# A change to a kernel

A Trainium2 kernel in Tile. Each change is traced through the code before it is run; then its result is given, and at the end why.

## The inputs

From the reference program:

~~~python
kernel_name = 'mk_gnn_resnorm_d2_gnn_r8_e5a633'
~~~

The reference program's inputs, by name, type and shape:

~~~text
x: float32 [6250, 256]
src: int32 [100000]
dst: int32 [100000]
L0_gnn_weight: float32 [512, 256]
L0_gnn_bias: float32 [256]
L1_gnn_W_gc: float32 [256, 256]
L1_gnn_b_gc: float32 [256]
L1_gnn_W_res: float32 [256, 256]
L1_gnn_b_res: float32 [256]
L1_gnn_Wg: float32 [256, 64]
L1_gnn_bg: float32 [64]
L1_gnn_w1: float32 [64, 256, 512]
L1_gnn_b1: float32 [64, 512]
L1_gnn_w2: float32 [64, 512, 256]
L1_gnn_b2: float32 [64, 256]
L1_gnn_gamma: float32 [256]
L1_gnn_beta: float32 [256]
~~~

## The kernel

This version passes the check below. Parts that the changes do not touch are left out, as marked.

~~~python
from contextlib import ExitStack
import concourse.bass as bass
import concourse.tile as tile
from concourse import mybir
from concourse.bass import ds
from concourse.masks import make_identity
from concourse._compat import with_exitstack
F32 = mybir.dt.float32
F16 = mybir.dt.float16
BF16 = mybir.dt.bfloat16
I32 = mybir.dt.int32
AF = mybir.ActivationFunctionType
OP = mybir.AluOpType
AX = mybir.AxisListType
PSUM = bass.MemoryType.PSUM
DRAM = bass.MemoryType.DRAM
P = 128
N = 6250
D = 256
E = 100000
# ... lines 21 to 24 left out
NT = (N + P - 1) // P
NCH = (E + P - 1) // P
ETAIL = E - (NCH - 1) * P
NPAD = NT * P
ACH, DCH = 200, 264
DENSE, EDGE, MORE = 448, 384, 368
ND = (EDGE + MORE + P - 1) // P
# ... lines 32 to 41 left out
OHB = 4
RBUF = (4, 6)
SECOND = {"x1": 2, "pT": 1, "t2": 2, "pB": 1, "pC": 1}
DX = D + NEXP
LAYER = {"xw": 3, "xb": 3, "po": 2, "o": 5, "rv": 2, "h3": 2}
# ... lines 47 to 50 left out
def edge_groups(c0, c1, width, most):
    groups = []
    while c0 < c1:
        g = 1
        while g < min(most, c1 - c0):
            e0, e1 = c0 * P, (c0 + g + 1) * P
            per = E * E / (2.0 * N * e1)
            if N * (e1 / E) ** 2 - N * (e0 / E) ** 2 + 1 + 5 * (e1 - e0) ** 0.5 / per > width:
                break
            g += 1
        groups.append((c0, g))
        c0 += g
# ... lines 63 to 69 stand in the diff
        e = c0 * P
        low.append(N * (e / E) ** 2 - 2.0 * N * e / E ** 2 * 5 * (e * (1 - e / E)) ** 0.5)
    last = []
    for t in range(NT):
        j = len(GGRP) - 1
        while j > 0 and low[j] >= (t + 1) * P:
            j -= 1
        last.append(j)
    need = [max([0] + [(t + 1) * P for t in range(NT) if last[t] < j]) for j in range(len(GGRP))]
    return last, need
TLAST, GNEED = tile_groups()
# ... lines 81 to 89 stand in the diff
            due = sorted((q for q in self.queue if q[0] <= self.now), key=lambda q: q[:2])
            if not due:
                return
            self.queue.remove(due[0])
            due[0][2]()
    def drain(self):
        while self.queue:
            self.advance()
class Track:
    def __init__(self, items, begin, end):
        self.items, self.n, self.done, self.begin, self.end = iter(items), len(items), 0, begin, end
    def at(self, step):
        due = self.n if step >= self.end else self.n * max(0, step + 1 - self.begin) // (self.end - self.begin)
        while self.done < due:
# ... lines 104 to 128 left out
):
    nc = tc.nc
    def inclusive_sums(pool, start, n, tag):
        cur, step = start, 1
        while step < n:
# ... lines 134 to 138 left out
    def ceil_div_p(pool, res, v, shape, tag):
        i = pool.tile(shape, I32, name=f"{tag}_i")
        nc.vector.tensor_scalar(i, v, float(P - 1), None, op0=OP.add)
# ... lines 142 to 164 left out
    gp = gpctx.enter_context(tc.tile_pool(name="gp", bufs=1, side="right"))
    acc = gp.tile([P, 2, NACC], F32, name="acc")
    deg = gp.tile([P, NT], F32, name="deg")
# ... lines 168 to 172 left out
    with ExitStack() as gctx:
# ... lines 174 to 180 left out
        ep1 = ep1ctx.enter_context(tc.tile_pool(name="ep1", bufs=1))
# ... lines 182 to 211 left out
        nothing = ep1.tile([P, 512], F32, name="nothing")
# ... lines 213 to 221 left out
        with tc.tile_pool(name="pl", bufs=1) as pl, tc.tile_pool(name="pps", bufs=1, space=PSUM) as pps:
# ... lines 223 to 241 left out
            first = pl.tile([P, NCH], F32, name="first")
            nc.vector.tensor_copy(first.rearrange("p (k c) -> p k c", k=2), pfirst[:, :, :half])
            base = pl.tile([P, NCH], F32, name="base")
            late = pl.tile([P, DCH], F32, name="late")
            groups = [(c0, c0, g) for c0, g in DGRP] + [(c0, c0, g) for c0, g in GGRP]
            runs = []
            for i, (c0, col, g) in enumerate(groups):
                if runs and runs[-1][3] == g and i not in (len(DGRP), 0):
                    runs[-1][4] += 1
                else:
                    runs.append([i, c0, col, g, 1])
            gbase = pl.tile([P, ng], F32, name="gbase")
            of_gathered = [r for r in runs if r[0] >= len(DGRP)]
            of_counted = [r for r in runs if r[0] < len(DGRP)]
# ... lines 256 to 265 left out
            nc.vector.tensor_sub(rel[:, DCH:], dst_f[:, DCH:], base[:, DCH:])
# ... lines 267 to 269 left out
            wins = slice(len(DGRP), ng)
            nc.vector.tensor_copy(base_i[:, wins], gbase[0:1, wins])
            nc.vector.tensor_scalar(wdst[:, wins], gbase[:, wins], iota_p, None, op0=OP.add)
# ... lines 273 to 276 left out
            nc.vector.memset(near[:, NG:], OUTSIDE)
            nc.vector.tensor_copy(near[:, :NG], rel[:, DCH:])
# ... lines 279 to 281 left out
            least = pl.tile([P, len(DGRP)], F32, name="least")
            for k, (a, b, lo_, hi_) in enumerate(((0, len(AGRP), 0, DENSE), (len(AGRP), len(DGRP), EDGE, EDGE + MORE))):
                v = least[:, a:b]
                nc.vector.tensor_scalar(v, gbase[:, a:b], float(-lo_), 0.0, op0=OP.add, op1=OP.max)
                nc.vector.tensor_scalar_min(v, v, float(hi_ - lo_ - DWIN))
                nc.vector.tensor_copy(base_i[:, a:b], least[0:1, a:b])
                nc.vector.scalar_tensor_tensor(v, v, float(lo_), gbase[:, a:b], op0=OP.add, op1=OP.not_equal)
            nc.vector.tensor_reduce(bad[:, 2:3], least, AX.X, OP.max)
            nc.vector.tensor_tensor(late, dst_f[:, :DCH], first[:, 1 : DCH + 1], op=OP.is_gt)
            nc.vector.tensor_reduce(bad[:, 3:4], late, AX.X, OP.max)
            nc.vector.tensor_sub(rel[:, :DCH], dst_f[:, :DCH], base[:, :DCH])
            out_w = pl.tile([P, NCH], F32, name="out_w")
            nc.vector.tensor_scalar(out_w[:, :DCH], rel[:, :DCH], float(DWIN), None, op0=OP.is_ge)
            nc.vector.tensor_scalar(out_w[:, DCH:], rel[:, DCH:], float(P), None, op0=OP.is_ge)
            nc.vector.scalar_tensor_tensor(out_w, rel, 0.0, out_w, op0=OP.is_lt, op1=OP.add)
            real = pl.tile([P, 1], F32, name="real")
            nc.vector.tensor_scalar(real, iota_p, float(ETAIL), None, op0=OP.is_lt)
            nc.vector.tensor_mul(out_w[:, NCH - 1 :], out_w[:, NCH - 1 :], real)
            nc.vector.tensor_reduce(bad[:, 0:1], out_w, AX.X, OP.max)
            nc.vector.tensor_tensor(need, gbase[:, len(DGRP) :], need, op=OP.is_lt)
            nc.vector.tensor_reduce(bad[:, 1:2], need, AX.X, OP.max)
            nc.vector.tensor_reduce(doubt, bad, AX.X, OP.max)
            hi_i = pl.tile([P, NCH], I32, name="hi_i")
            nc.vector.tensor_single_scalar(hi_i, src_i, 7, op=OP.arith_shift_right)
            nc.vector.memset(hi[:, NCH:], OUTSIDE)
            nc.vector.memset(lo[:, NCH:], 0.0)
            nc.vector.tensor_copy(hi[:, :NCH], hi_i)
            lo_i = pl.tile([P, NCH], I32, name="lo_i")
            nc.vector.tensor_single_scalar(lo_i, src_i, P - 1, op=OP.bitwise_and)
            nc.vector.tensor_copy(lo[:, :NCH], lo_i)
            nc.vector.scalar_tensor_tensor(rel[:, :DCH], hi_i[:, :DCH], float(DWIN), rel[:, :DCH],
                                           op0=OP.mult, op1=OP.add)
            nc.vector.tensor_scalar(real, real, -OUTSIDE, OUTSIDE, op0=OP.mult, op1=OP.add)
            nc.vector.tensor_add(hi[:, NCH - 1 : NCH], hi[:, NCH - 1 : NCH], real)
        cv = core.rearrange("(p r) d -> p r d", p=P)
        fills = [cv[:, r0 : r0 + 14, :] for r0 in range(0, 2 * NT, 14)]
        ordered = {mybir.EngineType.PE, mybir.EngineType.DVE, mybir.EngineType.Activation, mybir.EngineType.SP}
        trips = []
# ... lines 320 to 326 stand in the diff
                if turned is not None:
                    turned()
            def add():
# ... lines 330 to 337 stand in the diff
            return oh
        def dense_product(steps, psd, parts, side, windows):
            pd = {(h, w): psd.tile([P, b - a], F32, name=f"pd{h}{w}") for h in range(2) for w, (_, a, b, _) in enumerate(windows)}
            nxt = []
            def one(t, half):
                while half == 0 and len(nxt) < 3 and t + len(nxt) < NT:
                    nxt.append(parts(t + len(nxt)))
# ... lines 345 to 352 left out
            def add():
# ... lines 354 to 357 left out
            return [lambda t=t, k=k: one(t, k) for t in range(NT) for k in range(2)] + [lambda: steps.after(1, add)]
# ... lines 359 to 362 left out
        def any_order(table, counts):
            with ExitStack() as c:
                wk = c.enter_context(tc.tile_pool(name="wkx", bufs=2))
                ps = c.enter_context(tc.tile_pool(name="psx", bufs=2, space=PSUM))
                with tc.For_i(0, trips[0], 1) as ch:
# ... lines 368 to 385 left out
                    for w0_ in range(0, NPAD, P):
                        tw = wk.tile([P, 1], F32, name="tw")
                        nc.vector.tensor_scalar(tw, to, float(-w0_), None, op0=OP.add)
                        oh = wk.tile([P, P], F32, name="ohx")
                        nc.vector.tensor_scalar(oh, iota_row, tw, None, op0=OP.is_equal)
                        px = ps.tile([P, 2, P], F32, name="px")
# ... lines 392 to 395 left out
                        if counts:
                            pc = ps.tile([P, NT], F32, name="pc")
                            nc.tensor.matmul(pc[:, 0:1], oh, ones[:, 0:1], start=True, stop=True)
                            a = deg[:, w0_ // P : w0_ // P + 1]
                            nc.vector.tensor_add(a, a, pc[:, 0:1])
        xtv = x_t.rearrange("(k p) n -> p k n", p=P)
        x3v = x3_rows.rearrange("n s c -> n (s c)")
        h3v = h3_rows.rearrange("n h s c -> n (h s c)")
        def held(free, name):
# ... lines 405 to 411 stand in the diff
            yield 2
            yield from held(free, "xb")
# ... lines 414 to 419 stand in the diff
                nc.tensor.matmul(po, agg(k), w0[:, 2 + k, :], start=(k == 0), stop=(k == 1))
            yield 2
            if used is not None:
                used()
            yield from held(free, "o")
            o = wk.tile([P, D], F32, name="o", bufs=LAYER["o"])
            nc.vector.scalar_tensor_tensor(o, po, rdeg, xw, op0=OP.mult, op1=OP.add)
            free["xw"] += 1
            free["po"] += 1
# ... lines 429 to 436 left out
            nc.vector.reciprocal(ss, ss)
            nc.vector.scalar_tensor_tensor(o, o, ss, xb, op0=OP.mult, op1=OP.add)
            free["xb"] += 1
# ... lines 440 to 446 left out
            nc.vector.reciprocal(sd, sd)
# ... lines 448 to 450 left out
            nc.sync.dma_start(x1_rows[row, :], o)
            yield from held(free, "h3")
# ... lines 453 to 455 left out
            nc.scalar.activation(part[0], ov, AF.Copy, scale=rsq_out)
            yield 2
            yield from held(free, "rv")
            rv = wk.tile([P, 2, P], F32, name="rv", bufs=LAYER["rv"])
            nc.vector.scalar_tensor_tensor(rv, ov, rsq_out, part[0], op0=OP.mult, op1=OP.subtract)
            free["o"] += 1
            yield 1
            nc.scalar.copy(part[1], rv)
            yield 1
            nc.vector.tensor_sub(part[2], rv, part[1])
            free["rv"] += 1
            yield 1
            nc.sync.dma_start(h3v[row, :], h3.rearrange("p h s c -> p (h s c)"))
            free["h3"] += 1
        def staged(steps, gen):
            def go():
                wait = next(gen, None)
                if wait is not None:
                    steps.after(wait, go)
            go()
        with ExitStack() as c:
            wk = c.enter_context(tc.tile_pool(name="wkg", bufs=2))
            ps1 = c.enter_context(tc.tile_pool(name="ps1", bufs=1, space=PSUM))
            ps2 = c.enter_context(tc.tile_pool(name="ps2", bufs=2, space=PSUM))
            nbuf, xgrp = 9, 0
            while GGRP[xgrp][0] - DCH < FIRST:
                xgrp += 1
            xch = GGRP[xgrp][0]
            bufs = []
            rsq_out = wk.tile([P, NT], F32, name="rsq_out", bufs=1)
            rdegs = wk.tile([P, NT], F32, name="rdegs", bufs=1)
            ohp = None
            steps = Steps()
            complete = [-1]
            free = dict(LAYER)
            def edge_rows(pool, ch, dt):
                oh = pool.tile([P, P], dt, name="oh")
                r = rel[:, ch : ch + 1]
                if dt == F32 and ch % 2 and ch - DCH > 12:
                    nc.vector.tensor_scalar(oh, iota_row, r, None, op0=OP.is_equal)
                else:
                    nc.scalar.activation(oh, iota_row, AF.Abs, bias=r, scale=-1.0)
                    nc.scalar.activation(oh, oh, AF.Relu, bias=ones[:, 0:1], scale=-1.0)
# ... lines 499 to 504 stand in the diff
                    ohw = wk.tile([P, P], F32, name="ohw", bufs=2)
                    nc.vector.tensor_scalar(ohw, iota_row, wlo[:, j : j + 1], None, op0=OP.is_equal)
# ... lines 507 to 517 stand in the diff
                def more_rows(ch):
                    if ch >= NCH:
                        return
                    i = ch - DCH
                    if ch < xch:
                        ready.append(edge_rows(ohf, ch, F32))
                    else:
                        if i % OHB == 0 or near_now[0] is None:
                            near_now[0] = near4(ohp, i - i % OHB)
                        ready.append(near_now[0][:, :, i % OHB])
                near_now = [None]
                with tc.tile_pool(name="stf", bufs=1, side="right") as stf, \
                        tc.tile_pool(name="ohf", bufs=6, side="right") as ohf:
# ... lines 531 to 533 left out
                    for i in range(ahead):
                        more_rows(DCH + i)
                    for g_, (c0, g) in enumerate(GGRP[:xgrp]):
                        po = ps2.tile([P, D + 1], F32, name="po")
                        for ch in range(c0, c0 + g):
# ... lines 539 to 542 left out
                            nc.tensor.matmul(po, ready.pop(0), r, start=(ch == c0), stop=(ch == c0 + g - 1))
                            if ch == c0 + g - 1:
                                group_end(g_, po)
                            yield ch - DCH
                for i in range(ahead):
                    more_rows(xch + i)
                for g_, (c0, g) in enumerate(GGRP):
                    if g_ < xgrp:
                        continue
                    po = ps2.tile([P, D + 1], F32, name="po")
                    for ch in range(c0, c0 + g):
# ... lines 554 to 556 left out
                        oh = ready.pop(0)
                        for s in (2, 0, 1) if ch == c0 else (0, 1, 2):
                            w = D + (s == 2)
                            nc.tensor.matmul(po[:, :w], oh, r[:, s * D : s * D + w], start=(ch == c0 and s == 2),
                                             stop=(ch == c0 + g - 1 and s == 2))
                        if ch == c0 + g - 1:
                            group_end(g_, po)
                        yield ch - DCH
            def three(wx, t0):
# ... lines 566 to 572 left out
                nc.scalar.copy(x3[:, :n, 0, :], v)
# ... lines 574 to 576 left out
                nc.scalar.copy(x3[:, :n, 1, :], v)
# ... lines 578 to 581 left out
            def own(wx, psx, t):
                row = slice(t * P, (t + 1) * P)
                tt = wx.tile([P, 2, P], F32, name="tt")
                nc.sync.dma_start(tt, xtv[:, :, row])
                yield 4
                po = psx.tile([P, D], F32, name="px")
                for k in range(2):
                    nc.tensor.matmul(po, tt[:, k, :], w0[:, k, :], start=(k == 0), stop=(k == 1))
                yield 2
                xw = wx.tile([P, D], F32, name="xwo")
                nc.scalar.copy(xw, po)
                yield 2
                nc.sync.dma_start(xw_rows[row, :], xw)
# ... lines 595 to 608 left out
            def counts(ohc, psa):
                where = {}
                for j, (c0, g) in enumerate(DGRP):
# ... lines 612 to 614 left out
                def prepare(ch):
                    if ch >= DCH:
# ... lines 617 to 622 left out
                def add(j, pa):
# ... lines 624 to 628 left out
                    nc.scalar.copy(adj[:, :, ds(b + 1, DWIN - 1)], pa[:, :, 1:])
                def one(ch):
                    for k in range(0, 3) if ch == 0 else (2,):
                        prepare(ch + k)
                    j, first, last = where[ch]
# ... lines 634 to 636 left out
                    nc.tensor.matmul(pa[0].rearrange("p t w -> p (t w)"), low, places.pop(ch), start=first, stop=last)
                    by_source(low, high)
                    if last:
                        steps.after(2, lambda pa=pa[0]: add(j, pa))
                return [lambda ch=ch: one(ch) for ch in range(DCH)]
            def sources():
                made = {}
                def prepare(c0):
                    if c0 < NCH:
# ... lines 646 to 650 left out
                def one(c0):
                    for k in (0, 1) if c0 == DCH else (1,):
                        prepare(c0 + k * OHB)
                    ohs, ohh = made.pop(c0)
                    for k in range(min(OHB, NCH - c0)):
                        by_source(ohs[:, :, k], ohh[:, :, k])
                return [lambda c0=c0: one(c0) for c0 in range(DCH, NCH, OHB)]
            def by_destination(psg):
# ... lines 659 to 666 left out
                def add():
                    for w, (_, _, n, t) in enumerate(pieces):
                        a = deg[:n, t : t + 1]
                        nc.vector.tensor_add(a, a, pg[:n, w : w + 1])
                return [lambda w=w, t0=t0: some(w, t0, min(t0 + 7, NT)) for w in range(len(pieces))
                        for t0 in range(0, NT, 7)] + [lambda: steps.after(2, add)]
            def out_degrees(ph, psf):
# ... lines 674 to 680 left out
                nc.vector.tensor_scalar_min(doubt, pf, 1.0)
                for k, n in enumerate((NCH, NT)):
                    nc.vector.tensor_scalar(extra[:, k : k + 1], doubt[0:1, :], float(n), None, op0=OP.mult)
                nc.vector.tensor_scalar(sound, doubt, -1.0, 1.0, op0=OP.mult, op1=OP.add)
                nc.vector.tensor_scalar_max(rsq_out, hist, 1.0)
                nc.scalar.activation(rsq_out, rsq_out, AF.Sqrt)
# ... lines 687 to 698 stand in the diff
                cx, ca, cb, hold, cd, cg = (ExitStack() for _ in range(6))
                wx3 = cx.enter_context(tc.tile_pool(name="wx3", bufs=7))
                rows_of_g = gathered()
                next(rows_of_g)
                tracks = [Track([lambda t0=t0: staged(steps, three(wx3, t0)) for t0 in range(0, NT, 2)], 0, X_END)]
                size = 420
                tracks.append(Track([lambda v=v, a=a: nc.vector.memset(v[:, a : min(a + size, v.shape[1])], 0.0)
                                     for v, a0 in ((flat_a, by_pool), (flat_b, 0))
                                     for a in range(a0, v.shape[1], size)], 2, X_END + 4))
                due, wl, psl = 0.0, None, None
                psa, todo, dense_done = [None], list(range(ND, NT)) + list(range(ND)), 0
                def dense(end, adj, n, to):
# ... lines 711 to 716 left out
                    return Track(dense_product(steps, psd, parts, lambda x3, s, h: x3[:, s, h * P : (h + 1) * P],
                                               [(adj, 0, n, to)]), steps.now + 1, end)
                def work(i):
                    nonlocal due, wl, psl, ohp, dense_done
                    if i == X_END + 9:
                        cx.close()
                        st = c1.enter_context(tc.tile_pool(name="st", bufs=1))
                        for k in range(nbuf):
                            bufs.append(st.tile([P, 3 * D + 1], BF16, name=f"rows3{k}"))
# ... lines 726 to 730 left out
                        psx = ca.enter_context(tc.tile_pool(name="psx1", bufs=1, space=PSUM))
                        psa[0] = ca.enter_context(tc.tile_pool(name="psa", bufs=3, space=PSUM))
                        wx = ca.enter_context(tc.tile_pool(name="wx", bufs=3))
                        every = counts(ohc, psa)
                        tracks.append(Track(every[:ACH], i, A_END - 4))
                        tracks.append(Track(every[ACH:], A_END + 1, END - 4))
                        tracks.append(Track([lambda t=t: staged(steps, own(wx, psx, t)) for t in range(NT)],
                                            i + 4, A_END - 12))
                        tracks.append(Track(sources(), i + 8, END - 4))
                    if i == A_END:
                        ca.close()
                        psa[0] = cb.enter_context(tc.tile_pool(name="psb", bufs=2, space=PSUM))
                        tracks.append(dense(DA_END, adj_a, DENSE, 0))
                    if i == END:
                        cb.close()
                        with tc.tile_pool(name="psf", bufs=1, space=PSUM) as psf:
                            out_degrees(ph[0], psf)
                        hold.close()
                        wl = c1.enter_context(tc.tile_pool(name="wl", bufs=2))
                        psl = c1.enter_context(tc.tile_pool(name="psl", bufs=1, space=PSUM))
                        psg = cg.enter_context(tc.tile_pool(name="psg", bufs=1, space=PSUM))
                        tracks.append(Track(by_destination(psg), END + 4, DA_END))
                    for v in tracks:
                        v.at(i)
                    if i == DA_END + 3:
                        dense_done = DENSE // P
                        cd.close()
                        cg.close()
                        tracks.append(dense(DB_END, adj_b, MORE, EDGE))
                    if i == DB_END + 3:
                        dense_done = ND
# ... lines 762 to 771 stand in the diff
                while True:
                    work(i)
                    if i == END + 40:
                        for k, n in enumerate((NCH, NT)):
                            trips.append(nc.values_load(extra[0:1, k : k + 1], min_val=0, max_val=n))
                    if i < NG - 1:
                        next(rows_of_g)
                    elif not todo and not steps.queue:
# ... lines 780 to 785 left out
        nc.vector.tensor_scalar(deg, deg, sound, None, op0=OP.mult)
        any_order(x, True)
        nc.vector.tensor_scalar_max(rsq_in, deg, 1.0)
        nc.scalar.activation(rsq_in, rsq_in, AF.Sqrt)
        nc.vector.reciprocal(rsq_in, rsq_in)
        with ExitStack() as c:
            wk = c.enter_context(tc.tile_pool(name="wkr", bufs=1))
            ps = c.enter_context(tc.tile_pool(name="psr", bufs=1, space=PSUM))
            with tc.For_i(0, trips[1], 1) as t:
                agg = wk.tile([P, 2, P], F32, name="agg")
                nc.vector.tensor_copy(agg, acc[:, :, ds(t * P, P)])
                a = acc[:, :, ds(t * P, P)]
                nc.vector.tensor_sub(a, agg, agg)
                rdeg = wk.tile([P, 2], F32, name="rdeg")
                nc.vector.tensor_copy(rdeg[:, 0:1], deg[:, ds(t, 1)])
                nc.vector.tensor_copy(rdeg[:, 1:2], hist[:, ds(t, 1)])
                nc.vector.tensor_scalar_max(rdeg, rdeg, 1.0)
                nc.scalar.activation(rdeg[:, 1:2], rdeg[:, 1:2], AF.Sqrt)
                nc.vector.reciprocal(rdeg, rdeg)
                for _ in layer1(wk, ps, ds(t * P, P), lambda k: agg[:, k, :], rdeg[:, 0:1], rdeg[:, 1:2], dict(LAYER)):
                    pass
        ep1ctx.close()
        rt = gctx.enter_context(tc.tile_pool(name="rt", bufs=1))
# ... lines 809 to 818 left out
        for n, w in (("wres", L1_gnn_W_res), ("wgc", L1_gnn_W_gc)):
            wt = rt.tile([P, 2, DX], F32, name=n)
            nc.scalar.dma_start(wt[:, :, :D], w.rearrange("(k p) n -> p k n", p=P))
            wide.append(wt)
# ... lines 823 to 827 left out
        def widen(wk, ps):
            for w in wide:
                for k in range(2):
                    pn = ps.tile([P, 2, P], F32, name="pT")
# ... lines 832 to 835 left out
                    nc.scalar.copy(wt, pn)
                    yield 1
                    pc = ps.tile([P, NEXP], F32, name="pC")
# ... lines 839 to 841 left out
                    nc.scalar.copy(w[:, k, D:], pc)
# ... lines 843 to 849 left out
            pc = ps.tile([P, NEXP], F32, name="pC")
# ... lines 851 to 865 left out
        nc.vector.tensor_scalar(enum, iota_row[:, :NEXP], float(-NEXP), None, op0=OP.add)
# ... lines 867 to 873 left out
        tile_no = rt.tile([P, NT], F32, name="tile_no")
        nc.gpsimd.iota(tile_no, pattern=[[1, NT]], base=0, channel_multiplier=0,
                       allow_small_or_imprecise_dtypes=True)
        live = rt.tile([P, NT], F32, name="live")
        nc.vector.memset(live, 1.0)
        nc.vector.tensor_scalar(live[:, NT - 1 :], iota_p, float(rows(NT - 1)), None, op0=OP.is_lt)
        twice = rt.tile([P, 2], F32, name="twice")
        for s in range(2):
            nc.vector.tensor_scalar(twice[:, s : s + 1], iota_p, 2.0, float(s + 1), op0=OP.mult, op1=OP.add)
        def mixed(*lists):
            lists = [list(v) for v in lists]
            while any(lists):
# ... lines 886 to 892 stand in the diff
            nc.sync.dma_start(x1, x1_rows[row, :])
            yield 4
            yield from held(free, "pT")
            pn = ps.tile([P, 2, P], F32, name="pT")
            for k in range(2):
                nc.tensor.transpose(pn[:, k, :], x1[:, k * P : (k + 1) * P], ident)
            free["x1"] += 1
            yield 2
            yield from held(free, "t2")
            t2 = wk.tile([P, 2, P], F32, name="t2", bufs=SECOND["t2"])
            nc.scalar.copy(t2, pn)
            free["pT"] += 1
            yield 2
            yield from held(free, "pB")
            pr = pq.tile([P, DX], F32, name="pR")
# ... lines 908 to 913 stand in the diff
            free["t2"] += 1
            yield 2
            xl = wk.tile([P, DX], F32, name="xl")
            nc.scalar.activation(xl, pg, AF.Copy, scale=rsq)
            yield 1
            lg = xl[:, D:]
            sel = wk.tile([P, 2, NEXP], BF16, name="sel", bufs=3)
            at = wk.tile([P, 2], F32, name="at", bufs=3)
# ... lines 922 to 925 left out
            for s in range(2):
                first += [
                    lambda s=s: vec.tensor_reduce(top_t(s), lg, AX.X, OP.max),
                    lambda s=s: vec.scalar_tensor_tensor(tmp, lg, top_t(s), enum, op0=OP.is_equal, op1=OP.mult),
                    lambda s=s: vec.tensor_reduce(at[:, s : s + 1], tmp, AX.X, OP.min),
                    lambda s=s: vec.tensor_scalar(sel[:, s, :], enum, at[:, s : s + 1], None, op0=OP.is_equal)]
                if s == 0:
                    first.append(lambda: vec.scalar_tensor_tensor(lg, sel[:, 0, :], -1e30, lg, op0=OP.mult, op1=OP.add))
            if last is not None:
                first += [lambda s=s: vec.tensor_scalar(sel[:, s, :], sel[:, s, :], last, None, op0=OP.mult)
                          for s in range(2)]
            first += [lambda: vec.tensor_add(both, sel[:, 0, :], sel[:, 1, :]),
                      lambda: vec.tensor_scalar(place, at, float(CAP), float(NEXP * CAP + P), op0=OP.mult, op1=OP.add)]
            if last is not None:
                first.append(lambda: vec.tensor_scalar(place, place, last, None, op0=OP.mult))
            mixed(first, *([waiting.pop(0)] if waiting else []))
            free["pB"] += 1
            nc.sync.dma_start(xx_tok[row, :], xl[:, :D])
            yield 5
            yield from held(free, "pC")
            pc = ps.tile([P, NEXP], F32, name="pC")
# ... lines 947 to 950 left out
            slot = wk.tile([P, 2], F32, name="slot")
# ... lines 952 to 956 left out
            second = [
                lambda: vec.tensor_tensor(rank, sel, pc[:, None, :].to_broadcast([P, 2, NEXP]), op=OP.mult),
                lambda: vec.tensor_add(sofar, sofar, both),
                lambda: vec.tensor_reduce(slot, rank, AX.X, OP.add),
# ... lines 961 to 969 left out
            waiting.append(second)
            for _ in range(10 if last is None else 0):
                if second in waiting:
                    yield 1
            if second in waiting:
                waiting.remove(second)
                mixed(second)
            free["pC"] += 1
            yield 4
            rs = wk.tile([P, 2, 2, P], BF16, name="rs", bufs=3)
            for s in range(2):
                nc.scalar.activation(rs[:, s, 0, :], rw[:, s, :], AF.Copy, scale=twice[:, s : s + 1])
                nc.scalar.activation(rs[:, s, 1, :], rw[:, s, :], AF.Copy, scale=number)
            yield 3
            to_table([(rs[:, s, :, :], blk[:, s, :]) for s in range(2)])
        with ExitStack() as c:
            st = c.enter_context(tc.tile_pool(name="st2", bufs=1))
            ohg = c.enter_context(tc.tile_pool(name="ohg2", bufs=4))
# ... lines 988 to 990 left out
            nbuf, ng2 = 12, NCH - DCH
            bufs = [st.tile([P, 2, 3, P], BF16, name=f"rows3{i}") for i in range(nbuf)]
            steps = Steps()
            complete = [-1]
            free = dict(SECOND)
            def gathered3():
                ready = [near4(ohg, 0), near4(ohg, OHB)]
                for g_, (c0, g) in enumerate(GGRP):
                    po = both_po[:, g_ % 2, :, :]
                    for ch in range(c0, c0 + g):
                        i = ch - DCH
                        r = bufs[ch % nbuf]
                        gather_rows(r.rearrange("p h s c -> p (h s c)"), h3v, src_i[:, ch : ch + 1])
                        if i % OHB == 0 and i + 2 * OHB < ng2:
                            ready.append(near4(ohg, i + 2 * OHB))
                        oh = ready[0][:, :, i % OHB]
                        if i % OHB == OHB - 1:
                            ready.pop(0)
                        for s in range(3):
                            nc.tensor.matmul(po, oh, r[:, :, s, :], start=(ch == c0 and s == 0),
# ... lines 1011 to 1020 stand in the diff
                nc.sync.dma_start(x3, h3_rows[t * P : (t + 1) * P])
                return x3
            D2_END = 116
            T_GAP = (ng2 - D2_END - 12) / NT
            with tc.manual_schedule(engines=ordered), ExitStack() as c2:
                cd = ExitStack()
                psd = cd.enter_context(tc.tile_pool(name="psd2", bufs=1, space=PSUM))
                dense = Track(dense_product(steps, psd, parts3, lambda x3, s, h: x3[:, h, s, :],
                                            [(adj_a, 0, DENSE, 0), (adj_b, 0, MORE, EDGE)]), 2, D2_END)
                staged(steps, widen(wk, ps1))
                made, waiting, pw = [], [], []
                def to_table(pairs):
                    for rw, blk in pairs:
                        for i in range(2):
                            nc.tensor.matmul(pw[i], rw[:, i, :], blk, start=not made, stop=(len(made) == 2 * NT - 1))
                        made.append(rw)
                rows_of_g = gathered3()
                i, t, due = 0, 0, 0.0
                while i < ng2 or len(made) < 2 * NT or steps.queue:
                    if i < ng2:
                        next(rows_of_g)
                    dense.at(i)
                    if i == D2_END + 3:
                        cd.close()
# ... lines 1045 to 1059 stand in the diff
                        nc.sync.dma_start(v, zero[:, None, :].to_broadcast([P, v.shape[1], D]))
                    i += 1
                for _ in rows_of_g:
                    pass
                assert not fills
                for k in range(2):
# ... lines 1066 to 1069 left out
        with ExitStack() as c:
            wk = c.enter_context(tc.tile_pool(name="wkr2", bufs=1))
            ps = c.enter_context(tc.tile_pool(name="psr2", bufs=1, space=PSUM))
            with tc.For_i(0, trips[1], 1) as t:
                agg = wk.tile([P, 2, P], F32, name="agg")
                nc.vector.tensor_copy(agg, acc[:, :, ds(t * P, P)])
                col = wk.tile([P, 4], F32, name="col")
                for k, v in enumerate((rsq_in, live, tile_no)):
                    nc.vector.tensor_copy(col[:, k : k + 1], v[:, ds(t, 1)])
                best = wk.tile([P, 2], F32, name="best")
                def add_table(pairs):
                    pw = [ps.tile([P, NBLK], F32, name=f"pw{i}") for i in range(2)]
# ... lines 1082 to 1086 left out
                for _ in layer2(wk, ps, ps, ds(t * P, P), lambda k: agg[:, k, :], col[:, 0:1], lambda s: best[:, s : s + 1],
# ... lines 1088 to 1095 left out
    give = route.tile([P, NBLK + 2], I32, name="give")
# ... lines 1097 to 1100 left out
    with ExitStack() as c:
        rp = c.enter_context(tc.tile_pool(name="rp", bufs=1))
        wk = c.enter_context(tc.tile_pool(name="wkr", bufs=3))
        ps = c.enter_context(tc.tile_pool(name="psr", bufs=1, space=PSUM))
# ... lines 1105 to 1109 left out
        nc.vector.tensor_scalar(gate1, ex, 1.0, None, op0=OP.add)
        nc.vector.reciprocal(gate1, gate1)
# ... lines 1112 to 1114 left out
        ptot = ps.tile([P, NEXP], F32, name="ptot")
# ... lines 1116 to 1125 left out
        nc.vector.scalar_tensor_tensor(units[:, 1, :], units[:, 0, :], -2.0, nblk, op0=OP.mult, op1=OP.add)
# ... lines 1127 to 1131 left out
        for k in range(2):
            nc.vector.scalar_tensor_tensor(place[:, k, :], iota_row[:, :NEXP], float(BPE), place[:, k, :],
                                           op0=OP.mult, op1=OP.add)
        for k, done in enumerate((WSTATIC, NSTATIC)):
            nc.vector.tensor_scalar(more[:, k : k + 1], upto[k][0:1, NEXP - 1 : NEXP], float(-done), 0.0,
                                    op0=OP.add, op1=OP.max)
# ... lines 1138 to 1208 left out
    def unit(k, wk, ps, w1t, w2t, b2b, ix, xb, bias):
        nh = 2 - k
        pt = ps.tile([P, 2, 2, P], F32, name="pt")
# ... lines 1212 to 1241 left out
        for h in range(nh):
            po = ps.tile([P, D], F32, name="po")
# ... lines 1244 to 1252 left out
    with ExitStack() as c:
        wp = c.enter_context(tc.tile_pool(name="wp", bufs=4))
        gk = c.enter_context(tc.tile_pool(name="gkm", bufs=1))
        wk = c.enter_context(tc.tile_pool(name="wkm", bufs=3))
        ps = c.enter_context(tc.tile_pool(name="psm", bufs=2, space=PSUM))
# ... lines 1258 to 1293 left out
    with ExitStack() as c:
        fp = c.enter_context(tc.tile_pool(name="fp", bufs=1))
        wk = c.enter_context(tc.tile_pool(name="wkf", bufs=6))
# ... lines 1297 to 1317 left out
        with tc.manual_schedule(engines=ordered):
            with tc.tile_pool(name="pacc", bufs=1, space=PSUM) as pacc, tc.tile_pool(name="pd", bufs=3, space=PSUM) as pd:
# ... lines 1320 to 1363 left out
            with tc.tile_pool(name="pz", bufs=8, space=PSUM) as pz:
# ... lines 1365 to 1405 left out
                np_, lag, ahead = len(pairs), 2, 6
# ... lines 1407 to 1428 left out
def kernel(**inputs):
# ... lines 1430 to 1442 left out
    for name, v in laid:
        a = _np.ascontiguousarray(v)
        arrays[f"in_{name}_dram"] = a
        args.append(nc.dram_tensor(f"in_{name}_dram", a.shape, _mybir.dt.from_np(a.dtype), kind="ExternalInput").ap())
    for i, (shape, dtype) in enumerate(_OUTS):
        dt = _mybir.dt.from_np(_np.dtype(dtype))
        args.append(nc.dram_tensor(f"out_{i}_dram", shape, dt, kind="ExternalOutput").ap())
# ... lines 1450 to 1454 left out
~~~

## The check

Each version is built for the chip and then run in the instruction-level simulator with its race detector on. The run must end, and the outputs must be finite and agree with the reference within bounds. A version can fail by a data race, a semaphore race, a deadlock, NaN or inf, wrong values, a read of memory that it has not written, or a refusal by the build. The simulator fills memory that was never written with NaN and refuses most reads of bytes that still belong to an earlier tile. Tile gives a tile its slot at its first write; tiles of one tag take their slots in the order in which the code first writes them, while other ready work may be reordered; a deadlock over slots is found when the kernel is built.

## Change 1, to the kernel above

~~~diff
--- before.py
+++ after.py
@@ -63,7 +63,8 @@
     return groups
 AGRP = edge_groups(0, ACH, DWIN, DMAXG)
 DGRP = AGRP + edge_groups(ACH, DCH, DWIN, DMAXG)
-GGRP = edge_groups(DCH, NCH, P, 16)
+FINE = 24
+GGRP = edge_groups(DCH, NCH - FINE, P, 16) + edge_groups(NCH - FINE, NCH, P, 4)
 def tile_groups():
     low = []
     for c0, _ in GGRP:
@@ -81,9 +82,10 @@
 NG = NCH - DCH
 class Steps:
     def __init__(self):
-        self.now, self.queue = 0, []
+        self.now, self.queue, self.n = 0, [], 0
     def after(self, steps, fn):
-        self.queue.append((self.now + steps, len(self.queue), fn))
+        self.n += 1
+        self.queue.append((self.now + steps, self.n, fn))
     def advance(self):
         self.now += 1
         while True:
@@ -320,7 +322,7 @@
         def gather_rows(r, table, index):
             nc.gpsimd.indirect_dma_start(out=r, out_offset=None, in_=table,
                                          in_offset=bass.IndirectOffsetOnAxis(ap=index, axis=0))
-        def group_sums(steps, sums, pt, j, turned=None):
+        def group_sums(steps, sums, pt, j, turned=None, lag=(3, 5)):
             def turn():
                 for h in range(2):
                     nc.tensor.transpose(pt[:, h, :], sums[:, h * P : (h + 1) * P], ident)
@@ -330,8 +332,8 @@
                 b = nc.vector.value_load(base_i[0:1, j : j + 1], min_val=0, max_val=N - 1)
                 a = acc[:, :, ds(b, P)]
                 nc.vector.tensor_add(a, a, pt)
-            steps.after(3, turn)
-            steps.after(5, add)
+            steps.after(lag[0], turn)
+            steps.after(lag[1], add)
         def near4(pool, c0):
             oh = pool.tile([P, P, OHB], BF16, name="oh4")
             nc.vector.tensor_tensor(oh, iota_lo, near[:, None, c0 : c0 + OHB].to_broadcast([P, P, OHB]), op=OP.is_equal)
@@ -405,7 +407,7 @@
             while not free[name]:
                 yield 1
             free[name] -= 1
-        def layer1(wk, ps, row, agg, rdeg, rsq_out, free, used=None):
+        def layer1(wk, ps, row, agg, rdeg, rsq_out, free, used=None, ready=None, begin=None):
             yield from held(free, "xw")
             xw = wk.tile([P, D], F32, name="xw", bufs=LAYER["xw"])
             nc.sync.dma_start(xw, xw_rows[row, :])
@@ -414,6 +416,10 @@
             xb = wk.tile([P, D], F32, name="xb", bufs=LAYER["xb"])
             nc.sync.dma_start(xb, x[row, :])
             yield 2
+            while ready is not None and not ready():
+                yield 1
+            if begin is not None:
+                begin()
             yield from held(free, "po")
             po = ps.tile([P, D], F32, name="po1", bufs=LAYER["po"])
             for k in range(2):
@@ -499,6 +505,7 @@
                 return oh
             def group_end(g_, po):
                 j = len(DGRP) + g_
+                lag = (1, 1, 3, 5, 5, 6) if GGRP[g_][0] + GGRP[g_][1] < NCH - FINE else (0, 0, 0, 0, 1, 1)
                 sums = wk.tile([P, D + 1], F32, name="sums")
                 pt = ps1.tile([P, 3, P], F32, name="pt")
                 def turned():
@@ -507,11 +514,11 @@
                     ohn = wk.tile([P, NT], F32, name="ohn", bufs=2)
                     nc.vector.tensor_scalar(ohn, iota_row[:, :NT], whi[:, j : j + 1], sums[:, D:],
                                             op0=OP.is_equal, op1=OP.mult)
-                    steps.after(1, lambda: nc.tensor.matmul(pt[:, 2, :NT], ohw, ohn, start=True, stop=True))
-                steps.after(1, lambda: nc.scalar.copy(sums, po))
-                group_sums(steps, sums, pt[:, :2, :], j, turned)
-                steps.after(5, lambda: nc.vector.tensor_add(deg, deg, pt[:, 2, :NT]))
-                steps.after(6, lambda: complete.__setitem__(0, g_))
+                    steps.after(lag[0], lambda: nc.tensor.matmul(pt[:, 2, :NT], ohw, ohn, start=True, stop=True))
+                steps.after(lag[1], lambda: nc.scalar.copy(sums, po))
+                group_sums(steps, sums, pt[:, :2, :], j, turned, lag[2:4])
+                steps.after(lag[4], lambda: nc.vector.tensor_add(deg, deg, pt[:, 2, :NT]))
+                steps.after(lag[5], lambda: complete.__setitem__(0, g_))
             def gathered():
                 ahead = 4
                 ready = []
@@ -687,12 +694,14 @@
                 nc.vector.reciprocal(rsq_out, rsq_out)
             def first_layer(t, wl, psl):
                 rdeg = rdegs[:, t : t + 1]
-                nc.vector.tensor_scalar_max(rdeg, deg[:, t : t + 1], 1.0)
-                nc.vector.reciprocal(rdeg, rdeg)
                 row = slice(t * P, (t + 1) * P)
+                def begin():
+                    nc.vector.tensor_scalar_max(rdeg, deg[:, t : t + 1], 1.0)
+                    nc.vector.reciprocal(rdeg, rdeg)
                 staged(steps, layer1(wl, psl, row, lambda k: acc[:, k, row], rdeg, rsq_out[:, t : t + 1], free,
                                      lambda: nc.scalar.copy(acc[:, :, row],
-                                                            nothing[:, : 2 * P].rearrange("p (h c) -> p h c", h=2))))
+                                                            nothing[:, : 2 * P].rearrange("p (h c) -> p h c", h=2)),
+                                     lambda: TLAST[t] <= complete[0], begin))
             X_END, A_END, END = 44, 262, 320
             DA_END, DB_END, B_GAP = 386, 476, 3.8
             with tc.manual_schedule(engines=ordered), ExitStack() as c1:
@@ -762,10 +771,10 @@
                         cd.close()
                     if i > END + 2 and i >= due:
                         for t in todo:
-                            if TLAST[t] <= complete[0] and (t >= ND or t < dense_done):
+                            if TLAST[t] <= complete[0] + 1 and (t >= ND or t < dense_done):
                                 first_layer(t, wl, psl)
                                 todo.remove(t)
-                                due = max(due, i - 2) + B_GAP
+                                due = max(due, i - 2) + (B_GAP if i < NG - 8 else 1)
                                 break
                     steps.advance()
                 i = 0
@@ -886,7 +895,7 @@
                 for v in lists:
                     if v:
                         v.pop(0)()
-        def layer2(wk, ps, pq, row, agg, rsq, top_t, last, number, free, waiting, to_table):
+        def layer2(wk, ps, pq, row, agg, rsq, top_t, last, number, free, waiting, to_table, ready=None):
             vec = nc.vector
             yield from held(free, "x1")
             x1 = wk.tile([P, D], F32, name="x1", bufs=SECOND["x1"])
@@ -908,6 +917,8 @@
             for k in range(2):
                 nc.tensor.matmul(pr, t2[:, k, :], wres[:, k, :], start=(k == 0), stop=False)
             nc.tensor.matmul(pr, full_bf[:3, :], bias3, start=False, stop=True)
+            while ready is not None and not ready():
+                yield 1
             pg = pq.tile([P, DX], F32, name="pG")
             for k in range(2):
                 nc.tensor.matmul(pg, agg(k), wgc[:, k, :], start=(k == 0), stop=(k == 1))
@@ -1011,10 +1022,11 @@
                                              stop=(ch == c0 + g - 1 and s == 2))
                         if ch == c0 + g - 1:
                             sums = wk.tile([P, D], F32, name="sums")
-                            steps.after(1, lambda po=po, sums=sums: nc.scalar.copy(sums, po.rearrange("p h c -> p (h c)")))
+                            lag = (1, 3, 5, 6) if c0 + g < NCH - FINE else (0, 0, 0, 1)
+                            steps.after(lag[0], lambda po=po, sums=sums: nc.scalar.copy(sums, po.rearrange("p h c -> p (h c)")))
                             pt = ps1.tile([P, 2, P], F32, name="pt")
-                            group_sums(steps, sums, pt, len(DGRP) + g_)
-                            steps.after(6, lambda g_=g_: complete.__setitem__(0, g_))
+                            group_sums(steps, sums, pt, len(DGRP) + g_, None, lag[1:3])
+                            steps.after(lag[3], lambda g_=g_: complete.__setitem__(0, g_))
                         yield i
             def parts3(t):
                 x3 = wk.tile([P, 2, 3, P], BF16, name="x3", bufs=5)
@@ -1045,15 +1057,16 @@
                         psq = c2.enter_context(tc.tile_pool(name="psq", bufs=1, space=PSUM))
                         psw = c2.enter_context(tc.tile_pool(name="psw", bufs=1, space=PSUM))
                         pw += [psw.tile([P, NBLK], F32, name=f"pw{k}") for k in range(2)]
-                    if i > D2_END + 3 and i >= due and t < NT and TLAST[t] <= complete[0]:
+                    if i > D2_END + 3 and i >= due and t < NT and TLAST[t] <= complete[0] + 1:
                         row = slice(t * P, (t + 1) * P)
                         end = t == NT - 1
                         staged(steps, layer2(
                             wk, ps1, psq, row, lambda k, row=row: acc[:, k, row], rsq_in[:, t : t + 1],
                             lambda s, t=t: top[:, s, t : t + 1], live[:, t : t + 1] if end else None,
-                            tile_no[:, t : t + 1], free, waiting, to_table))
+                            tile_no[:, t : t + 1], free, waiting, to_table,
+                            lambda t=t: TLAST[t] <= complete[0]))
                         t += 1
-                        due = max(due, i - 4) + T_GAP
+                        due = max(due, i - 4) + (T_GAP if i < ng2 - 16 else 2)
                     steps.advance()
                     if i % 40 == 20 and fills:
                         v = fills.pop(0)
~~~

### Trace

1. The hunks in order.
 - `FINE = 24`: `GGRP` becomes two `edge_groups` calls, the second over the last 24 chunks with at most 4 each. This alters `NG`-side group indices, `TLAST`, `GNEED`, `ng` and the columns of `gbase`, `base_i`, `wlo`, `whi`.
 - `Steps`: the tie-break becomes a running counter `self.n`.
 - `group_sums`: the turn and add delays become `lag`.
 - `layer1`: new `ready` and `begin` before `po1`.
 - `group_end`: six delays, all shortened for late groups; PSUM tile `pt` (`ps1`, one buffer), `sums`, `deg`, `acc`.
 - `first_layer`: the `rdegs` writes move into `begin`.
 - Work loop: tiles start one group early, with `B_GAP` or 1 between them.
 - `layer2`: new `ready` before `pG`.
 - `gathered3`: late lags `(0, 0, 0, 1)`.
 - Second loop: early start, gap `T_GAP` or 2.

2. Groups. NCH = 782 (781·128 = 99968 < 100000), so NCH − FINE = 758. `edge_groups(264, 758, ...)` ends exactly at 758 because `g` is bounded by `c1 - c0`. The second call covers 758..781 in groups of at most 4, so at least 6 groups. The two lists join without a gap, and the width test is the same in both. `runs` merges by equal `g` with its break at `len(DGRP)`, and `gbase` is sized by `ng`. Where `ng` and `base_i` are sized is left out.

3. Steps counter. The old `len(self.queue)` could repeat or go backwards; the new one is the order of calls to `after`. `advance` first does `self.now += 1`, then repeatedly runs the least `(step, n)` with `q[0] <= self.now`. A function queued while `advance` runs, with delay 0, therefore gets step = the new `now` and a later `n`, and runs in the same call.

4. `group_end` for an early group, lag `(1, 1, 3, 5, 5, 6)`, called at now = T from `next(rows_of_g)`, which is outside `advance`. Copy at T+1, turn at T+3, `turned` queues the matmul at T+3+1 = T+4, add at T+5, deg add at T+5, complete at T+6. The matmul at T+4 comes before the deg add at T+5. These numbers equal the old ones, so this part closes.

5. `group_end` for a late group. The condition `GGRP[g_][0] + GGRP[g_][1] < NCH - FINE` is false for the group ending at 758 and for every fine one, so the lag is `(0, 0, 0, 0, 1, 1)`. Called at now = T, with counter base n, the queue receives:
 - (T, n+1) `nc.scalar.copy(sums, po)`
 - (T, n+2) `turn`
 - (T, n+3) `add`
 - (T+1, n+4) `nc.vector.tensor_add(deg, deg, pt[:, 2, :NT])`
 - (T+1, n+5) `complete`

 The next `advance` sets now = T+1, so all five are due in that one call.

6. Question: is the matmul into `pt[:, 2, :NT]` still in front of the deg add? Copy runs, then `turn`: two transposes into `pt[:, 0:2]`, then `turned()`, which builds `ohw` and `ohn` and calls `steps.after(lag[0], ... nc.tensor.matmul(pt[:, 2, :NT], ohw, ohn, ...))` with lag[0] = 0. At that moment `self.now` is T+1, so the key is (T+1, m) with m ≥ n+6. Next come `add` (T, n+3) and then the least of (T+1, n+4), (T+1, n+5) and (T+1, m). That is n+4, the deg add. The matmul is traced after it. The delay of the deg add is counted from T, while the delay of the matmul is counted from T+1; the one step between them is lost.

7. Could another function move the order? The sort uses only `(step, n)`, so other queued entries can stand between the two but cannot swap them. The first late group already meets it, on every schedule. Engine order does not repair it: Tile takes dependencies in traced order, so the `tensor_add` has no producer for `pt[:, 2, :NT]`, and the matmul becomes a write that waits for that read.

8. What does that read find? `pt = ps1.tile([P, 3, P], F32, name="pt")` is a new tile for each group in a pool of `bufs=1`: 3·128·4 = 1536 bytes of one 2 KiB bank. For this tile only bytes 0..1023 have been written, by the transposes. Bytes 1024..1219 (NT = 49 floats) were last written as the previous group's `pt`. The Trainium skill's PSUM page says a `first_mm` matmul clears written-bits, not data, so the chip itself would hold the previous group's counts there. The check's simulator refuses a read of bytes that still belong to an earlier tile, so the run stops at this read before a stale sum can reach `deg` and the outputs.

9. `layer1` and `first_layer`. Positional arguments match: `used`, `ready`, `begin`. `begin` writes `rdeg` before `po`'s later use in `scalar_tensor_tensor(o, po, rdeg, ...)`. The waiting generator holds `xw` and `xb` slots, but it only polls `complete`, which advances from the group queue independently of `free`. The poll therefore ends; the loop call in `any_order`'s successor passes no `ready`. No hang there.

10. `layer2` and `gathered3`. Late lags `(0, 0, 0, 1)`: copy, turn, add all at T with rising `n`, and no `turned`, so copy → transposes → add stays in order; complete follows at T+1. `pB` has one permit, so `pR` and `pG` are held by one tile at a time, and the wait between them ends with `complete`. This closes.

11. Weighing. One fault is certain: in the first layer, the group ending at chunk 758 traces the deg add before the matmul that fills `pt[:, 2, :NT]`. Finite stale counts would be the result where no ownership test exists; with that test, a read of another tile's leftover bytes should be reported first. The changes in steps 9 and 10 yield nothing earlier. The forecast is failure by an invalid read.

Verdict before the run: it reads memory that it has not written, or goes out of bounds (chance of passing: 4 in 100).

### Result

The version deadlocked.

~~~text
DeadlockException: Deadlock detected!
Tile pt_13377 (needed by I-13437, InstMatmult from kernel.py::328) is waiting for a slot of tag 'pt' (without tag= or offset=, a tile's tag is its name) of pool 'ps1' (bufs=1); all of that tag's slots are held by pt_13419.
If the tiles on a line above must be live at the same time, raise bufs= for their tag or give some of them another tag.
  line 1463, in kernel: with _tile.TileContext(nc) as tc:
~~~

## Trying a fix

`pt_13377` waits at the transposes of `turn`, while the newer `pt_13419` holds the only slot of `ps1`. Recounting `edge_groups` up to 758 gives groups ..., (742, 7), (749, 7), (756, 2). The group ending at 756, called at T, is early, so its `turn` has key T+3. The stub ending at 758, called at T+2, is late. Advance T+3 runs the stub's copy, `turn` and `add`, then the older `turn`, and only then the stub's deg add and matmul. PE order closes the circle. `FINE` made the stub and the lag test compressed it. The modes must change at a long group. `gathered3` has the same overtaking, so `complete` could run ahead of an older add. Step 6's separate matmul/deg-add reversal is mended too, by moving the deg add one step.

~~~diff
--- before.py
+++ after.py
@@ -506,5 +506,5 @@
             def group_end(g_, po):
                 j = len(DGRP) + g_
-                lag = (1, 1, 3, 5, 5, 6) if GGRP[g_][0] + GGRP[g_][1] < NCH - FINE else (0, 0, 0, 0, 1, 1)
+                lag = (1, 1, 3, 5, 5, 6) if GGRP[g_][0] + GGRP[g_][1] < NCH - FINE - 6 else (0, 0, 0, 0, 2, 2)
                 sums = wk.tile([P, D + 1], F32, name="sums")
                 pt = ps1.tile([P, 3, P], F32, name="pt")
@@ -1023,5 +1023,5 @@
                         if ch == c0 + g - 1:
                             sums = wk.tile([P, D], F32, name="sums")
-                            lag = (1, 3, 5, 6) if c0 + g < NCH - FINE else (0, 0, 0, 1)
+                            lag = (1, 3, 5, 6) if c0 + g < NCH - FINE - 6 else (0, 0, 0, 1)
                             steps.after(lag[0], lambda po=po, sums=sums: nc.scalar.copy(sums, po.rearrange("p h c -> p (h c)")))
                             pt = ps1.tile([P, 2, P], F32, name="pt")
~~~

The last early group now ends at 749 and has `complete` at T+6; the first late one ends at 756, called at T+7, so nothing overtakes. Late matmuls have key T+1 and deg adds T+2, which the stub two steps later still follows. No tile grows. The remaining risk is a fault that the deadlock hid, in the early tile starts or the closer spacing of `layer1` and `layer2`, whose permits appear to balance. Chance of passing: 77 in 100.

The patched version passed the check.

The run confirms that the build orders both loops and that the outputs agree; it was not run on a chip. The patch cures the fault. "The modes must change at a long group" is too strong: the slot cycle ends too if all the late group's `pt` uses come before the older `turn`. The deg adds and `complete` in `group_end` of the groups that were already late in change 1 come one step later than there. The `gathered3` line and the deg lag were not tested alone.

## Why change 1 failed

Tile frees a slot only after all the uses of its tile, and under `manual_schedule` the PE keeps traced order. Here the stub's `pt` holds the only slot and still has its matmul to come, traced on the PE behind the older group's transposes, which wait for that slot. This closes the cycle. A later use on another engine closes one only if it too must wait for the blocked write. In the kernel before the change all groups shared one lag, so turns kept group order.

The rule for the second fault, read from the code and not met by a run of its own: Tile takes dependencies in traced order, so a delay counted from `group_end` and one counted from inside `advance` must be compared on the same clock. Before the change the matmul had T+4 and the deg add T+5.

On a chip. The build stops while the instructions are being ordered, so no program exists and nothing reaches a chip.

The trace in hindsight. Step 5's keys are right, but it treats the late group as alone in the queue. Step 4 likewise traced the early group alone, and its "so this part closes" is false: the last early group is the one that waits in the message. Step 7 noted that "other queued entries can stand between the two" and did not look at the previous group's `turn`, which needs the same `bufs=1` slot. Step 2 closed the join "without a gap" and did not work out the remainder group, though `edge_groups` and its constants are printed.

Steps 6 and 8 found a real misorder, but the build stops earlier, so the predicted invalid read is not run, and the forecast in steps 8 and 11 names the wrong failure. For the first late group, step 8 also names the wrong owner of the bytes: the matmul of the group ending at 756 is not yet traced at the stub's deg add, so the counts there would be those of the group ending at 749. The patched version lacks this misorder, since the late deg add has key T+2 behind the matmul's T+1. Step 10 closed the second loop without testing overlap of neighbouring groups. There the late group's `pt` makes no cycle, as nothing of it follows `add`, but its `complete` at T+3 comes ahead of the older group's `add` at T+5.

To carry over. When a change gives some groups shorter delays, merge the queue of the last slow group with that of the first fast one, using real group sizes. For each single-slot PSUM tag, check that, while one group holds the slot, none of its remaining uses stands on an in-order engine behind another group's first write, or behind an instruction that waits for that write.
